# A change to a kernel

A Trainium2 kernel in raw Bass. Each change is traced through the code before it is run; then its result is given, and at the end why.

## The inputs

From the reference program:

~~~python
kernel_name = 'mk_decoder_postln_d1_seqx_r8_3b9038'
~~~

The reference program's inputs, by name, type and shape:

~~~text
x: float32 [4, 256, 256]
itok_BxS_13_99985: int32 [4, 256]
ctx_2048: float32 [4, 256, 256]
L0_attn_Wq: float32 [64, 256]
L0_attn_Wk: float32 [64, 256]
L0_attn_Wv: float32 [256, 256]
L0_attn_Wo: float32 [256, 256]
L0_ffn_Wr: float32 [256, 4]
L0_ffn_br: float32 [4]
L0_ffn_Wg: float32 [4, 256, 1024]
L0_ffn_Wu: float32 [4, 256, 1024]
L0_ffn_Wd: float32 [4, 1024, 256]
~~~

## The kernel

This version passes the check below. Parts that the changes do not touch are left out, as marked.

~~~python
from contextlib import ExitStack
import numpy as np
import concourse.bass as bass
from concourse import mybir
ALU = mybir.AluOpType
ACT = mybir.ActivationFunctionType
AX = mybir.AxisListType
F32 = mybir.dt.float32
F32R = mybir.dt.float32r
BF16 = mybir.dt.bfloat16
I32 = mybir.dt.int32
P = 128
D = 256
DK = D // P
BATCH, SEQ = 4, 256
TOKENS = BATCH * SEQ
CHUNKS = TOKENS // P
RANK = 64
E = 4
VOCAB = 12500
PER_EXPERT = VOCAB // E
F = 1024
NQ = 4
FQ = F // NQ
T = (TOKENS + E * (P - 1)) // P
EPS = 1e-5
FAR = float(1 << 20)
LOG, TOK, ROW = D, D + E, 264
XL = D + E
QKW = DK * 2 * RANK
REGION = TOKENS
BLOCKS2 = E * (REGION // P) + 1
PIECE = 512
GU = DK * 2 * FQ
CHUNK = GU + (FQ // P) * D
SLOTS = 3
CW = E + D + E
EARLY = 3
LATE = T - EARLY
SORTED = BATCH - 1
ROUTED = 7
WHOLE1 = -(-(TOKENS - E * (P - 1)) // P)
BLOCKS = E * CHUNKS
GROUPS = [(0, 3), (3, 5), (5, 7), (7, 9), (9, 11)]
ADDED_BY_PE = (T - 2, T - 1)
GROUP_OF = {t: n for n, (a, b) in enumerate(GROUPS) for t in range(a, b)}
GROUP_ENDING = {b - 1: n for n, (a, b) in enumerate(GROUPS)}
def route_kernel(nc, aw, xT_in, x_in, ids_in, wr_in, br_in, ctx_in, ctxn_in, wffn_in, out):
    scr1 = nc.dram_tensor("x1_sorted", (T * P, ROW), F32).ap()
    scr2 = nc.dram_tensor("x2_sorted", (BLOCKS2 * P, ROW), F32).ap()
    with ExitStack() as ctx:
        def sb(name, shape, dt=F32):
            return ctx.enter_context(nc.sbuf_tensor(name, shape, dt))
        def sem(name):
            return ctx.enter_context(nc.semaphore(name))
# ... lines 56 to 62 left out
        buf = sb("buf", [P, T, ROW])
        gate = sb("gate", [P, 2, FQ])
        hid = sb("hid", [P, 2, FQ])
        ones_f = sb("ones_f", [P, P])
        wrc = sb("wrc", [P, DK, E])
# ... lines 68 to 85 left out
        expert_of = sb("expert_of", [P, BLOCKS])
        expert_from = sb("expert_from", [P, E - 1])
        tile_no1 = sb("tile_no1", [P, T])
        ones32 = sb("ones32", [P, 3 * BLOCKS])
        prio = sb("prio", [P, E])
        mhalf = sb("mhalf", [P, T])
# ... lines 92 to 110 left out
        slot_of = sb("slot_of", [P, BLOCKS])
# ... lines 112 to 115 left out
        expert = sb("expert", [P, T])
        off1 = sb("off1", [P, T], I32)
# ... lines 118 to 124 left out
        mv = sb("mv", [P, 2, 2, 2])
        rstd = sb("rstd", [P, 2, 2])
# ... lines 127 to 133 left out
        has_slot = rows[:, T - 2:T, :].rearrange("p t c -> p (t c)")[:, 0:T * BLOCKS].rearrange("p (t j) -> p t j", t=T)
        cut = [0]
        def carve(n):
            cut[0] += n
            return arena[:, cut[0] - n:cut[0]]
# ... lines 139 to 151 left out
        HALF = E * CHUNK
        CTXN, CTX = E * DK * D, E * DK * CW
# ... lines 154 to 158 left out
        ctxn = w_hi[:, HALF:HALF + CTXN].bitcast(F32).rearrange("p (e k f) -> p e k f", e=E, k=DK)
        def x2s(t, part):
            o = t * 2 * D + part * D
            return xr[:, o:o + D]
        bank = [ctx.enter_context(nc.psum_tensor(f"bank{i}", [P, 512], F32)) for i in range(8)]
# ... lines 164 to 168 left out
        pMT = [bank[0][0:E, :], bank[1][0:E, :]]
# ... lines 170 to 183 left out
        qk_copied, z_copied, exp_done, aT_copied = (sem(n) for n in ("qk_copied", "z_copied", "exp_done", "aT_copied"))
        negmax_ready, o_read = sem("negmax_ready"), sem("o_read")
        var_ready, rstd_ready, row_ready = sem("var_ready"), sem("rstd_ready"), sem("row_ready")
# ... lines 187 to 192 left out
        d_ctxn = sem("d_ctxn")
        br_done, wrc_ready, m_done, router = (
            sem(n) for n in ("br_done", "wrc_ready", "m_done", "router"))
        mT_done, mT_copied = sem("mT_done"), sem("mT_copied")
# ... lines 197 to 200 left out
        nrs_ready, shift2_ready = sem("nrs_ready"), sem("shift2_ready")
        x2_ready, nmr_ready = sem("x2_ready"), sem("nmr_ready")
        mask_ready, r_done, slot_ready = (sem(n) for n in ("mask_ready", "r_done", "slot_ready"))
        tables, row_table = sem("tables"), sem("row_table")
        lexp_done, topw_ready = sem("lexp_done"), sem("topw_ready")
        out_ready = sem("out_ready")
        LN1, LN3 = 0, CHUNKS
        PIECES = CHUNK // PIECE
        LO_BY_DVE = range(4, 12)
        def wait_los(eng, end):
            by_dve = sum(k < end for k in LO_BY_DVE)
            if by_dve:
                eng.wait_ge(split_lo_dve, by_dve)
            if end > by_dve:
                eng.wait_ge(split_lo, end - by_dve)
        def piece_list(n):
            got = []
            for i in range(PIECES):
                q, e = divmod(n, E)
                o = ((q % 2) * E + e) * CHUNK + i * PIECE
                got.append((stage[:, n % SLOTS, i * PIECE:(i + 1) * PIECE], w_hi[:, o:o + PIECE], w_lo[:, o:o + PIECE]))
            return got
        all_pieces = [(n, i) + p for n in range(NQ * E) for i, p in enumerate(piece_list(n))]
        Q_PIECES = E * PIECES
        ACT_SPLITS = [2, 1, 3, 2, 2, 2]
        POOL_SPLITS = [4, 0, 0, 0, 0]
        assert sum(ACT_SPLITS) == sum(POOL_SPLITS) + len(LO_BY_DVE) == Q_PIECES
        share = [0, 1, 1, 2, 1, 2, 1, 2, 1, 1, 0]
        assert sum(share) == Q_PIECES and len(share) == T
        def quarter_pieces(q, t):
            a = q * Q_PIECES + sum(share[:t])
            return range(a, a + share[t])
        CONSTS = 23
# ... lines 234 to 236 left out
        def _(sp):
            xT_rows = xT_in.rearrange("p (k n) -> p k n", k=DK)
            def load_chunk(n):
                if n >= SLOTS:
                    wait_los(sp, (n - SLOTS + 1) * PIECES)
                sp.dma_start(stage[:, n % SLOTS, :], wffn_in[n]).then_inc(d_chunk[n % SLOTS], 16)
# ... lines 243 to 246 left out
            load_chunk(0)
            sp.dma_start(buf[:, 0:CHUNKS, 0:D], x_in.rearrange("p (c d) -> p c d", c=CHUNKS)).then_inc(d_x, 16)
            sp.wait_ge(pad_ready, 1)
            sp.dma_start(scr1[WHOLE1 * P:T * P, :].rearrange("(p r) c -> p r c", p=P),
                         padrow[:].unsqueeze(1).broadcast_to([P, T - WHOLE1, ROW])).then_inc(d_init1, 16)
            load_chunk(1)
            sp.dma_start(ctxn, ctxn_in.rearrange("p (e k f) -> p e k f", e=E, k=DK)).then_inc(d_ctxn, 16)
# ... lines 254 to 259 left out
            def sorted_rows(t):
                sp.dma_start(rows[:, t, :], scr1[t * P:(t + 1) * P, :]).then_inc(d_rows[t], 16)
# ... lines 262 to 271 left out
            def first_row(t):
                return sp.value_load(row2[0:1, t:t + 1], min_val=0, max_val=(BLOCKS2 - 1) * P)
            def routed_row(t, r):
                sp.dma_start(rows[:, t, :], scr2[bass.ds(r, P), :]).then_inc(d_rows[t], 16)
# ... lines 276 to 291 left out
        def _(pool):
            def const(ins):
                ins.then_inc(consts, 1)
                const.n += 1
# ... lines 296 to 324 left out
            const(g.memset(base8[:, :, E:E + 1], FAR / P))
            pool.wait_ge(consts, const.n)
            g.memset(padrow[:, TOK:TOK + 1], FAR).then_inc(pad_ready, 1)
            const(g.affine_select(out=ident[:], in_=ident[:], compare_op=ALU.is_equal, fill=0.0, base=0,
# ... lines 329 to 332 left out
                         allow_small_or_imprecise_dtypes=True))
            assert const.n == CONSTS
            def split(k):
                _, _, src, hi, lo = all_pieces[k]
                pool.wait_ge(split_hi, k + 1)
                g.tensor_tensor(out=lo, in0=src, in1=hi.bitcast(F32), op=ALU.subtract).then_inc(split_lo, 1)
            def root(n, buf, i):
                pool.wait_ge(var_ready, n + 1)
                g.tensor_tensor(out=rstd[:, buf, i:i + 1], in0=mv[:, buf, i, 1:2], in1=mhalf[:, 0:1],
                                op=ALU.pow).then_inc(rstd_ready, 1)
            def scatter1(c):
                pool.wait_ge(row_ready, c + 1)
                g.indirect_dma_start(out=scr1, out_offset=bass.IndirectOffsetOnAxis(ap=slot1[:, c:c + 1], axis=0),
                                     in_=buf[:, c, :], in_offset=None, bounds_check=T * P - 1,
                                     oob_is_err=False).then_inc(d_scat1[c // (2 * SORTED)], 16)
            done = 0
            for _ in range(POOL_SPLITS[0]):
                split(done)
                done += 1
            pool.wait_ge(route1, 1)
            pool.wait_ge(d_init1, 16)
            for b in range(BATCH):
                for i in range(2):
                    root(LN1 + 2 * b + i, b % 2, i)
                for i in range(2):
                    scatter1(2 * b + i)
                for _ in range(POOL_SPLITS[b + 1]):
                    split(done)
                    done += 1
            done += len(LO_BY_DVE)
            assert done == Q_PIECES
            def validity():
                for t in range(T):
                    pool.wait_ge(d_rows[t], 16)
                g.tensor_copy(buf[:, :, TOK], rows[:, :, TOK]).then_inc(valid_step, 1)
                g.tensor_scalar(out=valid[:], in0=rows[:, :, TOK], scalar1=float(TOKENS), scalar2=None,
                                op0=ALU.is_lt).then_inc(valid_step, 1)
                pool.wait_ge(valid_step, 2)
                g.tensor_tensor(out=prio2[:], in0=prio[:].unsqueeze(1).broadcast_to([P, T, E]),
                                in1=valid[:].unsqueeze(2).broadcast_to([P, T, E]), op=ALU.mult).then_inc(valid_ready, 1)
            def root2(n):
                a, b = GROUPS[n]
                pool.wait_ge(aggr2_ready, n + 1)
                g.tensor_scalar(out=ve2[:, a:b], in0=mv2[:, a:b, 1], scalar1=EPS, scalar2=None,
                                op0=ALU.add).then_inc(pool_step, 1)
                pool.wait_ge(pool_step, n + 1)
                g.tensor_tensor(out=rstd2[:, a:b], in0=ve2[:, a:b], in1=mhalf[:, a:b],
                                op=ALU.pow).then_inc(rstd2_ready, 1)
            def scatter2(t):
                pool.wait_ge(slot_ready, GROUP_OF[t] + 1)
                pool.wait_ge(x2_ready, t + 1)
                g.indirect_dma_start(out=scr2, out_offset=bass.IndirectOffsetOnAxis(ap=slot2[:, t:t + 1], axis=0),
                                     in_=buf[:, t, :], in_offset=None, bounds_check=E * REGION - 1,
                                     oob_is_err=False).then_inc(d_scat2[t // ROUTED], 16)
            validity()
            root2(0)
            root2(1)
            pool.wait_ge(d_init2, 32)
            for t in range(0, 3):
                scatter2(t)
# ... lines 393 to 398 left out
                scatter2(t)
            for q in range(NQ):
                for t in range(T):
                    if q < NQ - 1:
                        for k in quarter_pieces(q + 1, t):
                            split(k)
            root(LN3, 0, 0)
            for t in range(T):
                if t + 1 < T:
                    root(LN3 + t + 1, (t + 1) % 2, 0)
                pool.wait_ge(out_ready, t + 1)
                g.indirect_dma_start(out=out, out_offset=bass.IndirectOffsetOnAxis(ap=outidx[:, t:t + 1], axis=0),
                                     in_=buf[:, t, 0:D], in_offset=None, bounds_check=TOKENS - 1,
                                     oob_is_err=False).then_inc(d_out, 16)
        @block.tensor
        def _(pe):
            mm, tr = nc.tensor.matmul, nc.tensor.transpose
            def split_mm(dst, xhi, xlo, whi, wlo, start, stop):
                mm(dst, xhi, whi, start=start, stop=False)
                mm(dst, xhi, wlo, start=False, stop=False)
                return mm(dst, xlo, whi, start=False, stop=stop)
            idle_rhs = ones[:].unsqueeze(1).broadcast_to([P, 4, P])
            def idle_products(n):
                for _ in range(n):
                    mm(bank[2][:, :].rearrange("p (a b) -> p a b", a=4), ones[:], idle_rhs, start=True, stop=True)
            def qk_of(b):
                if b >= 1:
                    pe.wait_ge(qk_copied, 2 * b)
                for k in range(DK):
                    last = mm(pQK[:, 0:SEQ], wqk[:, k, :], xT[:, k, b * SEQ:(b + 1) * SEQ],
                              start=k == 0, stop=k == DK - 1)
                last.then_inc(qk_done, 1)
# ... lines 431 to 446 left out
            mm(pR1[:, 64:64 + E], ones[:], m1cum[:, CHUNKS, :], start=True, stop=True)
            mm(pR1[:, 72:72 + E], ones[:], m1cum[:, 2 * SORTED, :], start=True, stop=True).then_inc(r1_done, 1)
            pe.wait_ge(d_wr, 32)
            for k in range(DK):
                mm(pWrSum, ones_f[:], wr[:, k, :], start=k == 0, stop=k == DK - 1)
            mm(pBr, one_row[:], br[:], start=True, stop=True).then_inc(br_done, 1)
            offs = {}
            def ctx_off(t):
                offs[t] = pe.value_load(off1[0:1, t:t + 1], min_val=0, max_val=(E - 1) * DK * CW)
                return offs[t]
            def ctx_router():
                pe.wait_ge(d_ctxn, 16)
                pe.wait_ge(wrc_ready, 1)
                pe.wait_ge(route1, 1)
                for h in range(E // 2):
                    for k in range(DK):
                        last = mm(pMT[h].rearrange("p (e f) -> p e f", e=2), wrc[:, k, :], ctxn[:, 2 * h:2 * h + 2, k, :],
                                  start=k == 0, stop=k == DK - 1)
                    last.then_inc(mT_done, 1)
                pe.wait_ge(tables, 1)
                ctx_off(0)
                for h in range(E // 2):
                    pe.wait_ge(mT_copied, h + 1)
                    for c in range(2 * DK):
                        o = (h * 2 * DK + c) * E
                        last = tr(pM[:, o:o + E], mT[:, h, c * P:(c + 1) * P], ident[0:E, 0:E])
                    if h == 0:
                        idle_products(4)
                last.then_inc(m_done, 1)
            def z_of(b):
                pe.wait_ge(wvo_copied, 1)
                if b >= 1:
                    pe.wait_ge(z_copied, b)
                for i in range(2):
                    for k in range(DK):
                        o = b * SEQ + i * P
                        last = mm(pZ[:, i * D:(i + 1) * D], xT[:, k, o:o + P], wvo[:, k, :],
                                  start=k == 0, stop=k == DK - 1)
                last.then_inc(z_done, 1)
            def scores(b):
                pe.wait_ge(qk_copied, 2 * (b + 1))
                if b >= 2:
                    pe.wait_ge(exp_done, 2 * (b - 1))
                for i in range(2):
                    last = mm(pS[b % 2][:, i * SEQ:(i + 1) * SEQ], qk[:, b % 2, 0, i * P:(i + 1) * P],
                              qk[:, b % 2, 1, :], start=True, stop=True)
                last.then_inc(s_done, 1)
            def turn(b):
                pe.wait_ge(exp_done, 2 * (b + 1))
                if b >= 1:
                    pe.wait_ge(aT_copied, b)
                for j in range(2):
                    for i in range(2):
                        last = tr(pT[:, j * SEQ + i * P:j * SEQ + (i + 1) * P],
                                  at[:, b % 2, i, j * P:(j + 1) * P], ident[:])
                last.then_inc(t_done, 1)
            def mix(b):
                pe.wait_ge(aT_copied, b + 1)
                pe.wait_ge(z_copied, b + 1)
                pe.wait_ge(wrc_ready, 1)
                for i in range(2):
                    if b >= 1:
                        pe.wait_ge(o_read, 2 * (b - 1) + i + 1)
                    for j in range(2):
                        last = mm(pO[i][:, 0:D], aT[:, b % 2, j, i * P:(i + 1) * P],
                                  zt[:, b % 2, j, :], start=j == 0, stop=j == 1)
                    last.then_inc(o_done, 1)
            z_of(0)
            scores(0)
            pe.wait_ge(d_xT, 16)
            qk_of(1)
            z_of(1)
            scores(1)
            for b in range(BATCH):
                turn(b)
                if b + 2 < BATCH:
                    qk_of(b + 2)
                mix(b)
                if b + 2 < BATCH:
                    z_of(b + 2)
                    scores(b + 2)
            ctx_router()
            def tx(t):
                pe.wait_ge(d_rows[t], 16)
                if t >= 2:
                    pe.wait_ge(x1_copied, t - 1)
                for k in range(DK):
                    last = tr(pX[t % 2][:, k * P:(k + 1) * P], rows[:, t, k * P:(k + 1) * P], ident[:])
                last.then_inc(x_done, 1)
            def up(t):
                off = offs[t]
                pe.wait_ge(x1_copied, t + 1)
                if t >= 2:
                    pe.wait_ge(h_done, t - 1)
                for k in range(DK):
                    last = mm(pG[t % 2][:, 0:E + D], x1T[t % 2][:, k * P:(k + 1) * P], ctx_f[:, bass.ds(off + k * CW, E + D)],
                              start=k == 0, stop=k == DK - 1)
                last.then_inc(g_done, 1)
                if t + 1 < T:
                    ctx_off(t + 1)
            def th(t):
                pe.wait_ge(h_done, t + 1)
                if t >= 1:
                    pe.wait_ge(h1_copied, t)
                for k in range(DK):
                    last = tr(pH[:, k * P:(k + 1) * P], hid[:, t % 2, k * P:(k + 1) * P], ident[:])
                last.then_inc(ht_done, 1)
# ... lines 554 to 566 left out
            def rank(n):
                a, b = GROUPS[n]
                pe.wait_ge(mask_ready, n + 1)
                mm(pR[:, a:b, :], below[:], m2[:, a:b, :], start=False, stop=False, skip_group_check=True)
                for s in range(a, b):
                    end = T + 2 if s < ROUTED else T + 1
                    last = mm(pR[:, s + 1:end, :], ones[:], m2[:, s:s + 1, :].broadcast_to([P, end - s - 1, E + 1]),
                              start=False, stop=s == T - 1, skip_group_check=True)
                last.then_inc(r_done, 1)
            idle_products(5)
            pe.wait_ge(d_ctx, 16)
            pe.wait_ge(router, 2)
            pe.wait_ge(route1, 1)
            mm(pR[:, :, :], ones[:], base8[:], start=True, stop=False, skip_group_check=True)
            pe.wait_ge(o_read, CHUNKS)
            tx(0)
# ... lines 583 to 602 left out
            def ftx(t):
                pe.wait_ge(d_rows[t], 32)
                if t >= 2:
                    pe.wait_ge(xlo_done, t - 1)
                for k in range(DK):
                    last = tr(fX[t % 2][:, k * P:(k + 1) * P], rows[:, t, k * P:(k + 1) * P], ident[:])
                last.then_inc(x_done, 1)
            def w_off(j):
                t = items[j][1]
                offs[j] = pe.value_load(off2[0:1, t:t + 1], min_val=0, max_val=(E - 1) * CHUNK)
                return offs[j]
# ... lines 614 to 627 left out
            def fth(j):
                pe.wait_ge(h_done, T + j + 1)
                if j >= 2:
                    pe.wait_ge(hlo_done, j - 1)
                for k in range(FQ // P):
                    last = tr(fH[j % 2][:, k * P:(k + 1) * P], hid[:, (T + j) % 2, k * P:(k + 1) * P], ident[:])
                last.then_inc(ht_done, 1)
            def fdown(j):
                q, t = items[j]
                pe.wait_ge(hlo_done, j + 1)
                if j >= 2:
                    pe.wait_ge(y_read, T + j - 1)
                b = j % 2
                off = offs.pop(j)
                for k in range(FQ // P):
                    w = bass.ds(off + ((q % 2) * E * CHUNK + GU + k * D), D)
                    last = split_mm(fY[j % 2][:, 0:D], hT[:, b, 0, k * P:(k + 1) * P], hT[:, b, 1, k * P:(k + 1) * P],
                                    w_hi[:, w], w_lo[:, w], k == 0, k == FQ // P - 1)
                last.then_inc(y_done, 1)
# ... lines 647 to 669 left out
        def _(act):
# ... lines 671 to 674 left out
            def copy_qk(b):
                act.wait_ge(qk_done, b + 1)
                if b >= 2:
                    act.wait_ge(s_done, b - 1)
                for w in range(2):
                    a(qk[:, b % 2, w, :], pQK[w * RANK:(w + 1) * RANK, 0:SEQ], ACT.Copy).then_inc(qk_copied, 1)
            def copy_z(b):
                act.wait_ge(z_done, b + 1)
                if b >= 2:
                    act.wait_ge(o_done, 2 * (b - 1))
                a(zt[:, b % 2, :, :].rearrange("p c d -> p (c d)"), pZ[:, :], ACT.Copy).then_inc(z_copied, 1)
            def exps(b):
                act.wait_ge(negmax_ready, b + 1)
                if b >= 2:
                    act.wait_ge(t_done, b - 1)
                for i in range(2):
                    a(at[:, b % 2, i, :], pS[b % 2][:, i * SEQ:(i + 1) * SEQ], ACT.Exp, bias=negmax[:, b % 2, i:i + 1],
                      accum_out=esum[:, b % 2, i:i + 1]).then_inc(exp_done, 1)
            def split(k):
                n, _, src, hi, _ = all_pieces[k]
                act.wait_ge(d_chunk[n % SLOTS], 16 * (n // SLOTS + 1))
                if n >= E:
                    act.wait_ge(y_done, T + (n // E - 1) * T)
                a(hi, src, ACT.Copy).then_inc(split_hi, 1)
            act.wait_ge(consts, CONSTS)
            a(gate[:, 0, 0:1], ones_f[:, 0:1], ACT.Exp)
            done = [0]
            def splits(n):
                for _ in range(n):
                    split(done[0])
                    done[0] += 1
            copy_qk(0)
            copy_z(0)
            splits(ACT_SPLITS[0])
            copy_qk(1)
            exps(0)
            copy_z(1)
            splits(ACT_SPLITS[1])
            for b in range(BATCH):
                act.wait_ge(t_done, b + 1)
                if b >= 2:
                    act.wait_ge(o_done, 2 * (b - 1))
                a(aT[:, b % 2, :, :].rearrange("p j i -> p (j i)"), pT[:, :], ACT.Copy).then_inc(aT_copied, 1)
                if b + 1 < BATCH:
                    exps(b + 1)
                if b + 2 < BATCH:
                    copy_qk(b + 2)
                splits(ACT_SPLITS[2 + b])
                if b + 2 < BATCH:
                    copy_z(b + 2)
            assert done[0] == Q_PIECES
            a(gate[:, 0, 0:1], ones_f[:, 0:1], ACT.Silu)
            act.wait_ge(wrc_ready, 1)
            a(ctx4[:, :, :, 0:E], wrc[:].unsqueeze(1).broadcast_to([P, E, DK, E]), ACT.Copy).then_inc(router, 1)
            for h in range(E // 2):
                act.wait_ge(mT_done, h + 1)
                a(mT[:, h, :], pMT[h], ACT.Copy).then_inc(mT_copied, 1)
            act.wait_ge(m_done, 1)
            a(ctx4[:, :, :, E + D:CW], pM.rearrange("p (e k n) -> p e k n", e=E, k=DK), ACT.Copy).then_inc(router, 1)
            def x1copy(t):
                act.wait_ge(x_done, t + 1)
                if t >= 2:
                    act.wait_ge(g_done, t - 1)
                a(x1T[t % 2], pX[t % 2][:, 0:D], ACT.Copy).then_inc(x1_copied, 1)
            def silu(t):
                act.wait_ge(g_done, t + 1)
                if t >= 2:
                    act.wait_ge(h_done, t - 1)
                a(rows[:, t, LOG:LOG + E], pG[t % 2][:, 0:E], ACT.Copy)
                a(gate[:, t % 2, :], pG[t % 2][:, E:E + D], ACT.Silu).then_inc(silu_done, 1)
            def h1copy(t):
                act.wait_ge(ht_done, t + 1)
                if t >= 2:
                    act.wait_ge(y_done, t - 1)
                a(h1T[t % 2], pH[:, 0:D], ACT.Copy).then_inc(h1_copied, 1)
            def norm2(t):
                act.wait_ge(shift2_ready, t + 1)
                a(buf[:, t, 0:D], buf[:, t, 0:D], ACT.Identity, bias=nmr2[:, t:t + 1],
                  scale=rstd2[:, t:t + 1]).then_inc(x2_ready, 1)
            def shift2(n):
                s, e = GROUPS[n]
                act.wait_ge(rstd2_ready, n + 1)
                a(nrs2[:, s:e], rstd2[:, s:e], ACT.Copy, scale=-1.0).then_inc(nrs_ready, 1)
                act.wait_ge(nrs_ready, n + 1)
                for t in range(s, e):
                    a(nmr2[:, t:t + 1], mv2[:, t, 0:1], ACT.Identity, scale=nrs2[:, t:t + 1]).then_inc(shift2_ready, 1)
            def evict(t):
                act.wait_ge(y_done, t + 1)
                a(buf[:, t, 0:XL], pY[t % 2][:, 0:XL], ACT.Copy).then_inc(y_evicted, 1)
            SHIFT_AT = {6: 0, 9: 1, 10: 2}
            NORMS_AT = {7: (0, 1), 8: (2,), 9: (3, 4), 10: (5, 6)}
# ... lines 766 to 785 left out
            def fxhi(t):
                act.wait_ge(x_done, T + t + 1)
                a(x2s(t, 0), fX[t % 2][:, 0:D], ACT.Copy).then_inc(xhi_done, 1)
            def fsilu(j):
                act.wait_ge(g_done, T + j + 1)
                act.wait_ge(h_done, T + j - 1)
                a(gate[:, (T + j) % 2, :], fA[j % 2][:, 0:FQ], ACT.Silu).then_inc(silu_done, 1)
            def fhhi(j):
                act.wait_ge(ht_done, T + j + 1)
                act.wait_ge(y_done, T + j - 1)
                a(hT[:, j % 2, 0, :], fH[j % 2][:, 0:FQ], ACT.Copy).then_inc(hhi_done, 1)
            def norm_row(t):
                act.wait_ge(nmr_ready, t + 1)
                a(buf[:, t, 0:D], buf[:, t, 0:D], ACT.Identity, bias=nmr[:, t % 2:t % 2 + 1],
                  scale=rstd[:, t % 2, 0:1]).then_inc(out_ready, 1)
# ... lines 801 to 825 left out
        def _(dve):
            v = nc.vector
            steps = [0]
            def step(ins):
                steps[0] += 1
                ins.then_inc(dve_step, 1)
                dve.wait_ge(dve_step, steps[0])
            def per_block(counts):
                return counts.unsqueeze(2).broadcast_to([P, E, CHUNKS])
            def by_expert(row):
                return row.rearrange("p (e c) -> p e c", e=E)
            def running(out, flags):
                step(v.tensor_tensor_scan(out=out, data0=ones32[:, 0:flags.shape[1]], data1=flags, initial=0.0,
                                          op0=ALU.mult, op1=ALU.add))
            def early_flags(counts):
                step(v.tensor_tensor(out=by_expert(whole[:]), in0=per_block(counts), in1=ends[:], op=ALU.is_ge))
                running(nth[:], whole[:])
            def early_chosen():
                step(v.scalar_tensor_tensor(out=flags[:, 0, :], in0=nth[:], scalar=float(EARLY), in1=whole[:],
                                            op0=ALU.is_le, op1=ALU.mult))
# ... lines 846 to 857 left out
            for c in range(CHUNKS):
                v.tensor_tensor(out=m1cum[:, c + 1, :], in0=m1cum[:, c, :], in1=m1[:, c, :],
                                op=ALU.add).then_inc(m1_ready, 1)
                dve.wait_ge(m1_ready, c + 1)
            dve.wait_ge(wvo_done, 1)
# ... lines 863 to 865 left out
            v.scalar_tensor_tensor(out=wrc[:], in0=pWrSum.unsqueeze(1).broadcast_to([P, DK, E]), scalar=-1.0 / D,
                                   in1=wr[:], op0=ALU.mult, op1=ALU.add).then_inc(wrc_ready, 1)
            def maxes(b):
                dve.wait_ge(s_done, b + 1)
                v.tensor_reduce(out=negmax[:, b % 2, :], in_=pS[b % 2][:, :].rearrange("p (i j) -> p i j", i=2),
                                axis=AX.X, op=ALU.max, negate=True).then_inc(negmax_ready, 1)
            dve.wait_ge(consts, CONSTS)
            dve.wait_ge(r1_done, 1)
# ... lines 874 to 878 left out
            step(v.tensor_tensor(out=flags[:, 1, :], in0=whole[:], in1=flags[:, 0, :], op=ALU.subtract))
            step(v.tensor_tensor(out=flags[:, 2, :], in0=flags[:, 2, :], in1=whole[:], op=ALU.subtract))
            running(count3[:].rearrange("p s j -> p (s j)"), flags[:].rearrange("p s j -> p (s j)"))
            maxes(0)
            step(v.tensor_tensor(out=count3[:], in0=count3[:], in1=flags[:], op=ALU.mult))
            step(v.tensor_reduce(out=slot_of[:], in_=count3[:].rearrange("p s j -> p j s"), axis=AX.X, op=ALU.add))
            step(v.tensor_tensor(out=has_slot, in0=slot_of[:].unsqueeze(1).broadcast_to([P, T, BLOCKS]),
                                 in1=tile_no1[:].unsqueeze(2).broadcast_to([P, T, BLOCKS]), op=ALU.is_equal))
            step(v.tensor_tensor(out=has_slot, in0=has_slot,
                                 in1=expert_of[:].unsqueeze(1).broadcast_to([P, T, BLOCKS]), op=ALU.mult))
            step(v.tensor_reduce(out=expert[:], in_=has_slot, axis=AX.X, op=ALU.add))
            v.scalar_tensor_tensor(out=off1[:], in0=expert[:], scalar=float(DK * CW), in1=ones_f[:, 0:T],
                                   op0=ALU.mult, op1=ALU.mult).then_inc(tables, 1)
            maxes(1)
            step(v.scalar_tensor_tensor(out=shift[:, 1:BLOCKS + 1], in0=slot_of[:], scalar=float(P),
                                        in1=ends[:].rearrange("p e c -> p (e c)"), op0=ALU.mult, op1=ALU.subtract))
            step(v.tensor_tensor(out=step_of[:], in0=shift[:, 1:BLOCKS + 1], in1=shift[:, 0:BLOCKS], op=ALU.subtract))
            step(v.tensor_tensor(out=pos1[:], in0=pR1[:, 0:CHUNKS * E].rearrange("p (c e) -> p c e", e=E), in1=m1[:],
                                 op=ALU.mult))
# ... lines 898 to 903 left out
            step(v.tensor_reduce(out=moved[:], in_=reach, axis=AX.X, op=ALU.add))
            v.tensor_tensor(out=slot1[:], in0=key1[:], in1=moved[:], op=ALU.add).then_inc(route1, 1)
            def inverse_sums(b):
                dve.wait_ge(exp_done, 2 * (b + 1))
                step(v.reciprocal(rinv[:, b % 2, :], esum[:, b % 2, :]))
            def variance_eps(buf, i):
                return v.scalar_tensor_tensor(out=mv[:, buf, i, 1:2], in0=mv[:, buf, i, 1:2], scalar=EPS,
                                              in1=ones_f[:, 0:1], op0=ALU.add, op1=ALU.mult)
            def row_moments(b, i):
                c = 2 * b + i
                row = buf[:, c, 0:D]
                dve.wait_ge(o_done, c + 1)
                v.scalar_tensor_tensor(out=row, in0=pO[i][:, 0:D], scalar=rinv[:, b % 2, i:i + 1],
                                       in1=row, op0=ALU.mult, op1=ALU.add).then_inc(o_read, 1)
                dve.wait_ge(o_read, c + 1)
                step(v.bn_stats(stats[:, i, :], row))
                step(v.bn_aggr(mv[:, b % 2, i, :], stats[:, i, :]))
                variance_eps(b % 2, i).then_inc(var_ready, 1)
            def row_norm(b, i):
                dve.wait_ge(rstd_ready, LN1 + 2 * b + i + 1)
                row = buf[:, 2 * b + i, 0:D]
                v.scalar_tensor_tensor(out=row, in0=row, scalar=mv[:, b % 2, i, 0:1],
                                       in1=rstd[:, b % 2, i:i + 1].broadcast_to([P, D]),
                                       op0=ALU.subtract, op1=ALU.mult).then_inc(row_ready, 1)
            dve.wait_ge(d_x, 16)
            for b in range(BATCH):
                inverse_sums(b)
                row_moments(b, 0)
                row_moments(b, 1)
                if b + 2 < BATCH:
                    maxes(b + 2)
                row_norm(b, 0)
                row_norm(b, 1)
            def hidden(t):
                dve.wait_ge(silu_done, t + 1)
                if t >= 2:
                    dve.wait_ge(ht_done, t - 1)
                v.tensor_tensor(out=hid[:, t % 2, :], in0=pG[t % 2][:, E:E + D], in1=gate[:, t % 2, :],
                                op=ALU.mult).then_inc(h_done, 1)
            def residual(t):
                if t in ADDED_BY_PE:
                    dve.wait_ge(y_evicted, t - ADDED_BY_PE[0] + 1)
                    v.bn_stats(stats[:, t % 2, :], buf[:, t, 0:D]).then_inc(y_read, 1)
                    dve.wait_ge(y_read, t + 1)
                else:
                    dve.wait_ge(y_done, t + 1)
                    v.tensor_tensor(out=buf[:, t, 0:XL], in0=pY[t % 2][:, 0:XL], in1=rows[:, t, 0:XL],
                                    op=ALU.add).then_inc(y_read, 1)
                    dve.wait_ge(y_read, t + 1)
                    step(v.bn_stats(stats[:, t % 2, :], buf[:, t, 0:D]))
                last = v.bn_aggr(mv2[:, t, :], stats[:, t % 2, :])
                if t in GROUP_ENDING:
                    last.then_inc(aggr2_ready, 1)
            def choose(n):
                a, b = GROUPS[n]
                w = b - a
                lm = buf[:, a:b, LOG:LOG + E]
                if n == 0:
                    dve.wait_ge(valid_ready, 1)
                dve.wait_ge(rstd2_ready, n + 1)
                step(v.tensor_tensor(out=logit[:, a:b, :], in0=lm,
                                     in1=rstd2[:, a:b].unsqueeze(2).broadcast_to([P, w, E]), op=ALU.mult))
                step(v.tensor_tensor(out=logit[:, a:b, :], in0=logit[:, a:b, :],
                                     in1=br_all[:].unsqueeze(1).broadcast_to([P, w, E]), op=ALU.add))
                step(v.tensor_reduce(out=lmax[:, a:b], in_=logit[:, a:b, :], axis=AX.X, op=ALU.max))
                step(v.tensor_tensor(out=lm, in0=logit[:, a:b, :],
                                     in1=lmax[:, a:b].unsqueeze(2).broadcast_to([P, w, E]), op=ALU.subtract))
                step(v.scalar_tensor_tensor(out=lw[:, a:b, 0:E], in0=lm, scalar=0.0, in1=prio2[:, a:b, :],
                                            op0=ALU.is_ge, op1=ALU.mult))
                step(v.tensor_reduce(out=lwmax[:, a:b], in_=lw[:, a:b, :], axis=AX.X, op=ALU.max))
                v.tensor_tensor(out=m2[:, a:b, :], in0=lw[:, a:b, :],
                                in1=lwmax[:, a:b].unsqueeze(2).broadcast_to([P, w, E + 1]),
                                op=ALU.is_equal).then_inc(mask_ready, 1)
            def place(n):
                a, b = GROUPS[n]
                dve.wait_ge(mask_ready, n + 1)
                dve.wait_ge(r_done, n + 1)
                step(v.tensor_tensor(out=pos2[:, a:b, :], in0=pR[:, a:b, :], in1=m2[:, a:b, :], op=ALU.mult))
                with nc.allow_low_precision(reason="row numbers below 2^21, exact in the sum's fp32"):
                    v.tensor_reduce(out=slot2[:, a:b], in_=pos2[:, a:b, :], axis=AX.X, op=ALU.add).then_inc(slot_ready, 1)
            def row_tables(a, b):
                w = b - a
                step(v.tensor_tensor(out=is_slot[:, a:b, :], in0=nth[:].unsqueeze(1).broadcast_to([P, w, BLOCKS]),
                                     in1=tile_no[:, 0:w].unsqueeze(2).broadcast_to([P, w, BLOCKS]), op=ALU.is_le))
                step(v.tensor_reduce(out=block_no[:, a:b], in_=is_slot[:, a:b, :], axis=AX.X, op=ALU.add))
                v.scalar_tensor_tensor(out=row2[:, a:b], in0=block_no[:, a:b], scalar=float(P), in1=ones_f[:, 0:w],
                                       op0=ALU.mult, op1=ALU.mult).then_inc(row_table, 1)
                step(v.tensor_tensor(out=past[:, a:b, :], in0=block_no[:, a:b].unsqueeze(2).broadcast_to([P, w, E - 1]),
                                     in1=expert_from[:].unsqueeze(1).broadcast_to([P, w, E - 1]), op=ALU.is_ge))
                step(v.tensor_reduce(out=expert[:, a:b], in_=past[:, a:b, :], axis=AX.X, op=ALU.add))
                v.scalar_tensor_tensor(out=off2[:, a:b], in0=expert[:, a:b], scalar=float(CHUNK), in1=ones_f[:, 0:w],
                                       op0=ALU.mult, op1=ALU.mult).then_inc(tables, 1)
            def early_tables():
                dve.wait_ge(r_done, GROUP_OF[ROUTED - 1] + 1)
                early_flags(pR[:, T + 1, 0:E])
                row_tables(0, EARLY)
                early_chosen()
            def late_tables():
                step(v.tensor_tensor(out=by_expert(whole[:]), in0=per_block(pR[:, T, 0:E]), in1=begins[:], op=ALU.is_gt))
                step(v.tensor_tensor(out=whole[:], in0=whole[:], in1=flags[:, 0, :], op=ALU.subtract))
                running(nth[:], whole[:])
                row_tables(EARLY, T)
            def fxlo(t):
                dve.wait_ge(xhi_done, t + 1)
                v.tensor_tensor(out=x2s(t, 1), in0=fX[t % 2][:, 0:D], in1=x2s(t, 0).bitcast(F32),
                                op=ALU.subtract).then_inc(xlo_done, 1)
            for k in LO_BY_DVE:
                _, _, src, hi, lo = all_pieces[k]
                dve.wait_ge(split_hi, k + 1)
                v.tensor_tensor(out=lo, in0=src, in1=hi.bitcast(F32), op=ALU.subtract).then_inc(split_lo_dve, 1)
            for i in range(T):
                hidden(i)
                if i == 7:
                    residual(5)
                    choose(1)
                elif i == 9:
                    residual(7)
                    choose(2)
                else:
# ... lines 1023 to 1042 left out
            def fhidden(j):
                dve.wait_ge(silu_done, T + j + 1)
                dve.wait_ge(ht_done, T + j - 1)
                v.tensor_tensor(out=hid[:, (T + j) % 2, :], in0=fA[j % 2][:, FQ:2 * FQ], in1=gate[:, (T + j) % 2, :],
                                op=ALU.mult).then_inc(h_done, 1)
            def fhlo(j):
                dve.wait_ge(hhi_done, j + 1)
                v.tensor_tensor(out=hT[:, j % 2, 1, :], in0=fH[j % 2][:, 0:FQ],
                                in1=hT[:, j % 2, 0, :].bitcast(F32), op=ALU.subtract).then_inc(hlo_done, 1)
            def fsum(j):
                q, t = items[j]
                dve.wait_ge(y_done, T + j + 1)
                if q == 0:
                    v.tensor_copy(acc[:, t, :], fY[j % 2][:, 0:D]).then_inc(y_read, 1)
                elif q < NQ - 1:
                    v.tensor_tensor(out=acc[:, t, :], in0=fY[j % 2][:, 0:D], in1=acc[:, t, :],
                                    op=ALU.add).then_inc(y_read, 1)
                if q == NQ - 2:
                    dve.wait_ge(y_read, T + j + 1)
                    step(v.scalar_tensor_tensor(out=acc[:, t, :], in0=acc[:, t, :], scalar=topw[:, t:t + 1],
                                                in1=rows[:, t, 0:D], op0=ALU.mult, op1=ALU.add))
            def gates():
                dve.wait_ge(lexp_done, 1)
                step(v.reduce_sum(lsum[:], lexp[:], AX.X))
                step(v.reciprocal(topw[:], lsum[:]))
                step(v.tensor_copy(outidx[:], rows[:, :, TOK]))
            def finish(t):
                dve.wait_ge(y_done, T + len(items) - T + t + 1)
                r = buf[:, t, 0:D]
                v.scalar_tensor_tensor(out=r, in0=fY[(len(items) - T + t) % 2][:, 0:D], scalar=topw[:, t:t + 1],
                                       in1=acc[:, t, :], op0=ALU.mult, op1=ALU.add).then_inc(y_read, 1)
                dve.wait_ge(y_read, len(items) + t + 1)
                step(v.bn_stats(stats[:, t % 2, :], r))
                step(v.bn_aggr(mv[:, t % 2, 0, :], stats[:, t % 2, :]))
                variance_eps(t % 2, 0).then_inc(var_ready, 1)
            def finish_norm(t):
                dve.wait_ge(rstd_ready, LN3 + t + 1)
                if t >= 2:
                    dve.wait_ge(out_ready, t - 1)
                v.scalar_tensor_tensor(out=nmr[:, t % 2:t % 2 + 1], in0=mv[:, t % 2, 0, 0:1], scalar=-1.0,
                                       in1=rstd[:, t % 2, 0:1], op0=ALU.mult, op1=ALU.mult).then_inc(nmr_ready, 1)
            for i in range(len(items) + 3):
                if i == EARLY:
# ... lines 1086 to 1104 left out
def kernel(**inputs):
    import concourse.bacc as bacc
    from concourse.bass_utils import run_bass_kernel_spmd
    def rows_first(a, k):
        n = a.shape[-1]
        return np.ascontiguousarray(a.reshape(k, P, n).transpose(1, 0, 2).reshape(P, k * n))
# ... lines 1111 to 1135 left out
    args = [nc.dram_tensor(n, a.shape, mybir.dt.from_np(a.dtype), kind="ExternalInput").ap() for n, a in arrays.items()]
    out = nc.dram_tensor("out_tokens", (TOKENS, D), F32, kind="ExternalOutput").ap()
# ... lines 1138 to 1141 left out
~~~

## The check

Each version is built for the chip and then run in the instruction-level simulator with its race detector on. The run must end, and the outputs must be finite and agree with the reference within bounds. A version can fail by a data race, a semaphore race, a deadlock, NaN or inf, wrong values, a read of memory that it has not written, or a refusal by the build. The simulator fills memory that was never written with NaN and refuses most reads of bytes that still belong to an earlier tile. The race detector takes semaphore waits and drains, with what follows from them, as order. Queue order serves between TensorE's matmuls and transposes, except in the row-tile case below; on another engine it does not order a compute instruction's write after an earlier compute instruction's read, whatever the distance. It also counts as data races, when nothing orders them, two engines on one PSUM bank and 32-partition quadrant, reads included; two matmuls from different row tiles of one tiling mode into one bank and quadrant; and two Pool instructions in which different Q7 cores both read or both write the same 16 partitions, the cores being counted from each operand's start partition. A wait on an engine's compute instruction covers its earlier compute instructions. Most reads of SBUF or PSUM bytes last written under another tensor's name are refused, padding included.

## Change 1, to the kernel above

~~~diff
--- before.py
+++ after.py
@@ -204,9 +204,10 @@
         tables, row_table = sem("tables"), sem("row_table")
         lexp_done, topw_ready = sem("lexp_done"), sem("topw_ready")
         out_ready = sem("out_ready")
-        LN1, LN3 = 0, CHUNKS
+        LN3 = CHUNKS
         PIECES = CHUNK // PIECE
         LO_BY_DVE = range(4, 12)
+        LOS_BEFORE, LOS_BEHIND = 4, [2, 2]
         def wait_los(eng, end):
             by_dve = sum(k < end for k in LO_BY_DVE)
             if by_dve:
@@ -222,7 +223,7 @@
             return got
         all_pieces = [(n, i) + p for n in range(NQ * E) for i, p in enumerate(piece_list(n))]
         Q_PIECES = E * PIECES
-        ACT_SPLITS = [2, 1, 3, 2, 2, 2]
+        ACT_SPLITS = [2, 1, 3, 1, 2, 2, 1]
         POOL_SPLITS = [4, 0, 0, 0, 0]
         assert sum(ACT_SPLITS) == sum(POOL_SPLITS) + len(LO_BY_DVE) == Q_PIECES
         share = [0, 1, 1, 2, 1, 2, 1, 2, 1, 1, 0]
@@ -336,9 +337,13 @@
                 _, _, src, hi, lo = all_pieces[k]
                 pool.wait_ge(split_hi, k + 1)
                 g.tensor_tensor(out=lo, in0=src, in1=hi.bitcast(F32), op=ALU.subtract).then_inc(split_lo, 1)
-            def root(n, buf, i):
-                pool.wait_ge(var_ready, n + 1)
-                g.tensor_tensor(out=rstd[:, buf, i:i + 1], in0=mv[:, buf, i, 1:2], in1=mhalf[:, 0:1],
+            def roots1(b):
+                pool.wait_ge(var_ready, 2 * b + 2)
+                g.tensor_tensor(out=rstd[:, b % 2, :], in0=mv[:, b % 2, :, 1], in1=mhalf[:, 0:2],
+                                op=ALU.pow).then_inc(rstd_ready, 1)
+            def root3(t):
+                pool.wait_ge(var_ready, LN3 + t + 1)
+                g.tensor_tensor(out=rstd[:, t % 2, 0:1], in0=mv[:, t % 2, 0, 1:2], in1=mhalf[:, 0:1],
                                 op=ALU.pow).then_inc(rstd_ready, 1)
             def scatter1(c):
                 pool.wait_ge(row_ready, c + 1)
@@ -352,8 +357,7 @@
             pool.wait_ge(route1, 1)
             pool.wait_ge(d_init1, 16)
             for b in range(BATCH):
-                for i in range(2):
-                    root(LN1 + 2 * b + i, b % 2, i)
+                roots1(b)
                 for i in range(2):
                     scatter1(2 * b + i)
                 for _ in range(POOL_SPLITS[b + 1]):
@@ -402,10 +406,10 @@
                     if q < NQ - 1:
                         for k in quarter_pieces(q + 1, t):
                             split(k)
-            root(LN3, 0, 0)
+            root3(0)
             for t in range(T):
                 if t + 1 < T:
-                    root(LN3 + t + 1, (t + 1) % 2, 0)
+                    root3(t + 1)
                 pool.wait_ge(out_ready, t + 1)
                 g.indirect_dma_start(out=out, out_offset=bass.IndirectOffsetOnAxis(ap=outidx[:, t:t + 1], axis=0),
                                      in_=buf[:, t, 0:D], in_offset=None, bounds_check=TOKENS - 1,
@@ -454,15 +458,22 @@
             def ctx_off(t):
                 offs[t] = pe.value_load(off1[0:1, t:t + 1], min_val=0, max_val=(E - 1) * DK * CW)
                 return offs[t]
+            def router_product(h, k):
+                if k == 0 and h == 0:
+                    pe.wait_ge(d_ctxn, 16)
+                    pe.wait_ge(wrc_ready, 1)
+                    pe.wait_ge(qk_copied, 2 * BATCH)
+                if k == 0 and h == 1:
+                    pe.wait_ge(z_copied, BATCH)
+                last = mm(pMT[h].rearrange("p (e f) -> p e f", e=2), wrc[:, k, :], ctxn[:, 2 * h:2 * h + 2, k, :],
+                          start=k == 0, stop=k == DK - 1)
+                if k == DK - 1:
+                    last.then_inc(mT_done, 1)
             def ctx_router():
-                pe.wait_ge(d_ctxn, 16)
-                pe.wait_ge(wrc_ready, 1)
                 pe.wait_ge(route1, 1)
-                for h in range(E // 2):
-                    for k in range(DK):
-                        last = mm(pMT[h].rearrange("p (e f) -> p e f", e=2), wrc[:, k, :], ctxn[:, 2 * h:2 * h + 2, k, :],
-                                  start=k == 0, stop=k == DK - 1)
-                    last.then_inc(mT_done, 1)
+                router_product(0, 1)
+                router_product(1, 0)
+                router_product(1, 1)
                 pe.wait_ge(tables, 1)
                 ctx_off(0)
                 for h in range(E // 2):
@@ -471,7 +482,7 @@
                         o = (h * 2 * DK + c) * E
                         last = tr(pM[:, o:o + E], mT[:, h, c * P:(c + 1) * P], ident[0:E, 0:E])
                     if h == 0:
-                        idle_products(4)
+                        idle_products(3)
                 last.then_inc(m_done, 1)
             def z_of(b):
                 pe.wait_ge(wvo_copied, 1)
@@ -517,14 +528,21 @@
             qk_of(1)
             z_of(1)
             scores(1)
-            for b in range(BATCH):
-                turn(b)
-                if b + 2 < BATCH:
-                    qk_of(b + 2)
-                mix(b)
-                if b + 2 < BATCH:
-                    z_of(b + 2)
-                    scores(b + 2)
+            turn(0)
+            qk_of(2)
+            mix(0)
+            z_of(2)
+            scores(2)
+            turn(1)
+            qk_of(3)
+            mix(1)
+            turn(2)
+            scores(3)
+            mix(2)
+            z_of(3)
+            turn(3)
+            router_product(0, 0)
+            mix(3)
             ctx_router()
             def tx(t):
                 pe.wait_ge(d_rows[t], 16)
@@ -573,7 +591,7 @@
                     last = mm(pR[:, s + 1:end, :], ones[:], m2[:, s:s + 1, :].broadcast_to([P, end - s - 1, E + 1]),
                               start=False, stop=s == T - 1, skip_group_check=True)
                 last.then_inc(r_done, 1)
-            idle_products(5)
+            idle_products(3)
             pe.wait_ge(d_ctx, 16)
             pe.wait_ge(router, 2)
             pe.wait_ge(route1, 1)
@@ -710,18 +728,27 @@
             exps(0)
             copy_z(1)
             splits(ACT_SPLITS[1])
-            for b in range(BATCH):
+            def copy_aT(b):
                 act.wait_ge(t_done, b + 1)
                 if b >= 2:
                     act.wait_ge(o_done, 2 * (b - 1))
                 a(aT[:, b % 2, :, :].rearrange("p j i -> p (j i)"), pT[:, :], ACT.Copy).then_inc(aT_copied, 1)
-                if b + 1 < BATCH:
-                    exps(b + 1)
-                if b + 2 < BATCH:
-                    copy_qk(b + 2)
-                splits(ACT_SPLITS[2 + b])
-                if b + 2 < BATCH:
-                    copy_z(b + 2)
+            copy_aT(0)
+            exps(1)
+            copy_qk(2)
+            splits(ACT_SPLITS[2])
+            copy_z(2)
+            copy_aT(1)
+            copy_qk(3)
+            exps(2)
+            splits(ACT_SPLITS[3])
+            copy_aT(2)
+            splits(ACT_SPLITS[4])
+            exps(3)
+            splits(ACT_SPLITS[5])
+            copy_z(3)
+            copy_aT(3)
+            splits(ACT_SPLITS[6])
             assert done[0] == Q_PIECES
             a(gate[:, 0, 0:1], ones_f[:, 0:1], ACT.Silu)
             act.wait_ge(wrc_ready, 1)
@@ -882,13 +909,6 @@
             maxes(0)
             step(v.tensor_tensor(out=count3[:], in0=count3[:], in1=flags[:], op=ALU.mult))
             step(v.tensor_reduce(out=slot_of[:], in_=count3[:].rearrange("p s j -> p j s"), axis=AX.X, op=ALU.add))
-            step(v.tensor_tensor(out=has_slot, in0=slot_of[:].unsqueeze(1).broadcast_to([P, T, BLOCKS]),
-                                 in1=tile_no1[:].unsqueeze(2).broadcast_to([P, T, BLOCKS]), op=ALU.is_equal))
-            step(v.tensor_tensor(out=has_slot, in0=has_slot,
-                                 in1=expert_of[:].unsqueeze(1).broadcast_to([P, T, BLOCKS]), op=ALU.mult))
-            step(v.tensor_reduce(out=expert[:], in_=has_slot, axis=AX.X, op=ALU.add))
-            v.scalar_tensor_tensor(out=off1[:], in0=expert[:], scalar=float(DK * CW), in1=ones_f[:, 0:T],
-                                   op0=ALU.mult, op1=ALU.mult).then_inc(tables, 1)
             maxes(1)
             step(v.scalar_tensor_tensor(out=shift[:, 1:BLOCKS + 1], in0=slot_of[:], scalar=float(P),
                                         in1=ends[:].rearrange("p e c -> p (e c)"), op0=ALU.mult, op1=ALU.subtract))
@@ -920,13 +940,23 @@
                 step(v.bn_aggr(mv[:, b % 2, i, :], stats[:, i, :]))
                 variance_eps(b % 2, i).then_inc(var_ready, 1)
             def row_norm(b, i):
-                dve.wait_ge(rstd_ready, LN1 + 2 * b + i + 1)
+                dve.wait_ge(rstd_ready, b + 1)
                 row = buf[:, 2 * b + i, 0:D]
                 v.scalar_tensor_tensor(out=row, in0=row, scalar=mv[:, b % 2, i, 0:1],
                                        in1=rstd[:, b % 2, i:i + 1].broadcast_to([P, D]),
                                        op0=ALU.subtract, op1=ALU.mult).then_inc(row_ready, 1)
+            def middle_offsets():
+                step(v.tensor_tensor(out=has_slot, in0=slot_of[:].unsqueeze(1).broadcast_to([P, T, BLOCKS]),
+                                     in1=tile_no1[:].unsqueeze(2).broadcast_to([P, T, BLOCKS]), op=ALU.is_equal))
+                step(v.tensor_tensor(out=has_slot, in0=has_slot,
+                                     in1=expert_of[:].unsqueeze(1).broadcast_to([P, T, BLOCKS]), op=ALU.mult))
+                step(v.tensor_reduce(out=expert[:], in_=has_slot, axis=AX.X, op=ALU.add))
+                v.scalar_tensor_tensor(out=off1[:], in0=expert[:], scalar=float(DK * CW), in1=ones_f[:, 0:T],
+                                       op0=ALU.mult, op1=ALU.mult).then_inc(tables, 1)
             dve.wait_ge(d_x, 16)
             for b in range(BATCH):
+                if b == BATCH - 1:
+                    middle_offsets()
                 inverse_sums(b)
                 row_moments(b, 0)
                 row_moments(b, 1)
@@ -1007,12 +1037,17 @@
                 dve.wait_ge(xhi_done, t + 1)
                 v.tensor_tensor(out=x2s(t, 1), in0=fX[t % 2][:, 0:D], in1=x2s(t, 0).bitcast(F32),
                                 op=ALU.subtract).then_inc(xlo_done, 1)
-            for k in LO_BY_DVE:
+            def low_part(k):
                 _, _, src, hi, lo = all_pieces[k]
                 dve.wait_ge(split_hi, k + 1)
                 v.tensor_tensor(out=lo, in0=src, in1=hi.bitcast(F32), op=ALU.subtract).then_inc(split_lo_dve, 1)
+            los = iter(LO_BY_DVE)
+            for _ in range(LOS_BEFORE):
+                low_part(next(los))
             for i in range(T):
                 hidden(i)
+                for _ in range(LOS_BEHIND[i] if i < len(LOS_BEHIND) else 0):
+                    low_part(next(los))
                 if i == 7:
                     residual(5)
                     choose(1)
@@ -1076,7 +1111,7 @@
                 step(v.bn_aggr(mv[:, t % 2, 0, :], stats[:, t % 2, :]))
                 variance_eps(t % 2, 0).then_inc(var_ready, 1)
             def finish_norm(t):
-                dve.wait_ge(rstd_ready, LN3 + t + 1)
+                dve.wait_ge(rstd_ready, BATCH + t + 1)
                 if t >= 2:
                     dve.wait_ge(out_ready, t - 1)
                 v.scalar_tensor_tensor(out=nmr[:, t % 2:t % 2 + 1], in0=mv[:, t % 2, 0, 0:1], scalar=-1.0,
~~~

### Trace

1. Hunks in order.
- `LN1` goes; `LOS_BEFORE, LOS_BEHIND = 4, [2, 2]` added.
- `ACT_SPLITS` gets seven entries.
- Pool: `root` becomes `roots1(b)` (both halves, one `rstd_ready`) and `root3(t)`; callers follow.
- PE: `router_product(h, k)` split out, with waits on `qk_copied` and `z_copied`; `pMT` is banks 0 and 1.
- `idle_products` 4 to 3 and 5 to 3 (bank 2).
- PE attention loop unrolled in a new order; `router_product(0, 0)` goes before `mix(3)`.
- ACT loop unrolled in a new order.
- DVE: the `off1` chain moves to `middle_offsets()` at b = 3; it uses `has_slot` in `rows[:, T-2:T]` and `tables`.
- DVE: `row_norm` waits b + 1, `finish_norm` BATCH + t + 1.
- DVE: low parts split 4, 2, 2 around `hidden(0)` and `hidden(1)`.

2. Counts. CHUNK = 1024 + 512 = 1536, PIECES = 3, Q_PIECES = 12. New ACT sum: 2+1+3+1+2+2+1 = 12; Pool 4 plus DVE 8 = 12, so the assert holds. Low parts 4+2+2 = 8 = len(range(4, 12)). The visible uses of `LN1` are all replaced.

3. Do the root semaphores still line up? `var_ready` still gains one per `variance_eps`. `roots1(0)` waits 2, `roots1(2)` 6, `roots1(3)` 8; `root3(0)` waits 9 and `root3(10)` 19. `rstd_ready` reaches 4 after phase one; `row_norm(3, ·)` waits 4, `finish_norm(0)` waits 5, matching `BATCH + t + 1`. Operands: `mv[:, b%2, :, 1]` is [P, 2] with step 2, `mhalf[:, 0:2]` lies in the [P, T] constant that `root2` also slices, out is [P, 2]; all SBUF, the same op on Pool. Both variances are written before `var_ready` is 2b + 2.

4. Reuse of `rstd` and `mv`. `roots1(2)` overwrites `rstd[:, 0, :]`, read by `row_norm(0, ·)`. Its wait for 6 is met by DVE instructions after those reads, and a wait on an engine's compute instruction covers its earlier compute instructions. DVE rewrites `mv[:, 0]` at b = 2, after `row_norm(0)` waited for `rstd_ready` 1, which completes the Pool read. Closed both ways.

5. Can the new PE and ACT orders lock? PE after `scores(1)`: `turn(0)` (exp 2), `qk_of(2)` (qk 4), `mix(0)`, `z_of(2)` (z 2), `scores(2)` (qk 6), `turn(1)` (exp 4, aT 1), `qk_of(3)` (qk 6), `mix(1)`, `turn(2)` (exp 6, aT 2), `scores(3)` (qk 8, exp 4), `mix(2)` (aT 3, z 3), `z_of(3)` (z 3), `turn(3)` (exp 8), then `mix(3)` (z 4, aT 4).
ACT: `copy_aT(0)`, `exps(1)`, `copy_qk(2)`, `copy_z(2)` (o_done 2), `copy_aT(1)`, `copy_qk(3)` (qk_done 4), `exps(2)` (negmax 3), `copy_aT(2)` (t_done 3), `exps(3)` (negmax 4), `copy_z(3)` (z_done 4), `copy_aT(3)`.
`exps(2)` needs `maxes(2)`, in DVE b = 0 after `mix(0)` and `scores(2)`. `turn(2)` needs that `exps(2)`, and `copy_qk(3)` is before it, so qk 8 arrives for `scores(3)`. `maxes(3)` in DVE b = 1 needs `scores(3)`, which needs nothing of `row_norm(1)`. `mix(2)` needs o_read 3 and 4, given in `row_moments(1)` before `maxes(3)`. `copy_z(3)` follows `exps(3)`, and `z_of(3)` needs only z 3. No cycle.

6. Are the double buffers safe in that order? `copy_qk(3)` waits s_done 2, `exps(3)` t_done 2, `copy_aT(3)` and `copy_z(3)` o_done 4. These producers still complete in batch order, so each old count names the same batch. `scores(3)` writes `pS[1]` after exp 4, and `maxes(1)` came before `exps(1)`.

7. Does early `router_product(0, 0)` collide? It writes bank 0 after `qk_copied` 8, and bank 1 is only touched after `z_copied` 4. This fits pQK in bank 0 and pZ in bank 1; those assignments are left out. Was the old `route1` wait guarding something now bypassed? `mix(2)` already waited on o_read 3, incremented by DVE after `route1`, so those pR1 reads are covered. `wrc_ready` and `d_ctxn` are waited for. The group stays open over `mix(3)`, which writes pO; the Trainium skill's PSUM page says a starting matmul clears bits of its own bank and written quadrants only. `mix(3)` must not share bank 0, and pQK in use throughout alongside pO makes that untenable. `mT_done` reaches 1 after `(0, 1)` and 2 after `(1, 1)`, as ACT expects.

8. Does late `has_slot` overwrite loaded rows? T = 11, BLOCKS = 32: 352 of 528 elements in `rows` tiles 9 and 10. Early scatters (c 0..5) signal `d_scat1[0]`; c 6 and 7 signal `d_scat1[1]`. `middle_offsets` runs after `row_norm(2, 1)` and before row_ready 7. The SP waits before `sorted_rows` are left out. Only (768 − 508)/128, rounded up to 3 tiles, is guaranteed whole from six chunks, so tiles 9 and 10 need the scatters of batch 3, which wait row_ready 7 and 8, after `middle_offsets`. `slot_of`, `expert_of` and `tile_no1` are their own tensors. `off1` is read by PE after `tables` 1, still waited for in `ctx_router`; `shift` needs only the stepped `slot_of`.

9. Low parts behind `hidden`. They wait `split_hi` up to 12, all issued by ACT before Silu. `load_chunk(5)` waits 5 DVE parts and `load_chunk(6)` 8, so they now follow `hidden(0)` and `hidden(1)`, which need `d_rows[0]` and `d_rows[1]`. Would SP put those loads before the first sorted rows? That order is left out; printed lines show no cycle. Chunk 3, needed for pieces 9 to 11, waits only `split_lo` 3, given by Pool's first four splits. The moved writes of `lo` are later than before, with the counters unchanged.

10. `z_of(3)` now reads xT after `mix(2)` and `scores(3)`. Any reuse of xT's bytes is in left-out lines, so nothing printed makes a race. Fewer idle products write the same bank 2, and carry no increments.

11. Weighing. No printed line leads to a fault. The riskiest new access is `has_slot` over rows 9 and 10, closed by `pool.wait_ge(row_ready, c + 1)` ahead of the last scatters; next is bank 0, closed by `pe.wait_ge(qk_copied, 2 * BATCH)`. The remaining doubt is SP's unseen load order. The forecast is a pass.

Verdict before the run: it passes the check (chance of passing: 82 in 100).

### Result

The version passed the check. It also gave the right result on a Trainium2 chip.

## Why change 1 passed

A near version deadlocked:

~~~text
DeadlockException: Deadlock detected!
simulate(): machine quiescent with 18 timeline(s) still parked — deadlock:
  core 0 I-334: parked on SemWait { wait: SyncWait { sync_type: semaphore, id: 147, ant_name: Some("var_ready"), wait_mode: sem_ge_imm, wait_value: Some(6), wait_reg: None }, receive_overhead_ns: 35 }
  core 0 I-4031: parked on SemWait { wait: SyncWait { sync_type: semaphore, id: 137, ant_name: Some("z_done"), wait_mode: sem_ge_imm, wait_value: Some(4), wait_reg: None }, receive_overhead_ns: 4 }
[cut]
~~~

From that version to this one:

~~~diff
--- before.py
+++ after.py
@@ -224,5 +224,5 @@
         all_pieces = [(n, i) + p for n in range(NQ * E) for i, p in enumerate(piece_list(n))]
         Q_PIECES = E * PIECES
-        ACT_SPLITS = [2, 1, 3, 2, 2, 2]
+        ACT_SPLITS = [2, 1, 3, 1, 2, 2, 1]
         POOL_SPLITS = [4, 0, 0, 0, 0]
         assert sum(ACT_SPLITS) == sum(POOL_SPLITS) + len(LO_BY_DVE) == Q_PIECES
@@ -729,16 +729,25 @@
             copy_z(1)
             splits(ACT_SPLITS[1])
-            for b in range(BATCH):
+            def copy_aT(b):
                 act.wait_ge(t_done, b + 1)
                 if b >= 2:
                     act.wait_ge(o_done, 2 * (b - 1))
                 a(aT[:, b % 2, :, :].rearrange("p j i -> p (j i)"), pT[:, :], ACT.Copy).then_inc(aT_copied, 1)
-                if b + 1 < BATCH:
-                    exps(b + 1)
-                if b + 2 < BATCH:
-                    copy_qk(b + 2)
-                splits(ACT_SPLITS[2 + b])
-                if b + 2 < BATCH:
-                    copy_z(b + 2)
+            copy_aT(0)
+            exps(1)
+            copy_qk(2)
+            splits(ACT_SPLITS[2])
+            copy_z(2)
+            copy_aT(1)
+            copy_qk(3)
+            exps(2)
+            splits(ACT_SPLITS[3])
+            copy_aT(2)
+            splits(ACT_SPLITS[4])
+            exps(3)
+            splits(ACT_SPLITS[5])
+            copy_z(3)
+            copy_aT(3)
+            splits(ACT_SPLITS[6])
             assert done[0] == Q_PIECES
             a(gate[:, 0, 0:1], ones_f[:, 0:1], ACT.Silu)
~~~

The easiest thing to break was ACT's queue order against PE's new order. PE now issues `scores(3)`, `mix(2)`, `z_of(3)`, so the fourth `z_done` comes only after `mix(2)`, which waits `aT_copied` 3. ACT must therefore run `copy_aT(2)` ahead of `copy_z(3)`. The unrolled ACT list does so: `copy_aT(2)`, then `exps(3)`, then `copy_z(3)`.

The near version kept ACT's loop. At b = 1 it runs `copy_aT(1)`, `exps(2)`, `copy_qk(3)`, its splits, then `copy_z(3)`, and only at b = 2 the copy for `turn(2)`. `copy_z(3)` waits `z_done` 4, `z_of(3)` sits behind `mix(2)`, and `mix(2)` waits the copy queued behind `copy_z(3)`. The uncut lines of the message show one wait of the cycle and one starved behind it; PE's wait on `aT_copied` 3 is not among them: I-4031 parked on `z_done` 4, likely `copy_z(3)`, and I-334 on `var_ready` 6, likely `roots1(2)`, starved because `row_moments(2, 0)` waits `o_done` 5 from `mix(2)`.

The deciding rule comes from code and message: an engine takes its waits in queue order, so a wait placed ahead of the instruction it depends on never ends. The old PE loop was safe because `z_of(b + 2)` followed `mix(b)`, so `z_of(3)` needed only `mix(1)`.

The passing run and the chip run agree.

The trace in hindsight. Step 5 decided it: it walked both queues and placed `copy_aT(2)` ahead of `copy_z(3)`, with `z_of(3)` behind `mix(2)`, the pair whose order deadlocks in the near version. Step 11 ranked `has_slot` and bank 0 higher, but the cycle had been checked. Steps 7 (banks of pQK, pZ and pO), 8 (waits before `sorted_rows`), 9 (SP's load order) and 10 (reuse of xT) rested on left-out lines. The result settles those doubts for this version: no collision was reported and SP's order did not lock.

To carry over. When one engine's loop is unrolled into a new order, walk every other queue's waits against it: here each ACT copy that PE needs before a product must stand ahead of the ACT wait on a later product.
